# Reordered drain of the last two blocks in the token phase, across ScalarE, TensorE and VectorE

A Trainium2 kernel in raw Bass, reviewed for correctness before it was run.

## The reference

~~~python
import numpy as np
import jax
import jax.numpy as jnp
def _softmax(x, axis=-1):
    return jax.nn.softmax(x, axis=axis)
def _gelu(x):
    return jax.nn.gelu(x, approximate=True)
def _silu(x):
    return jax.nn.silu(x)
def _sigmoid(x):
    return jax.nn.sigmoid(x)
def _layernorm(x, axis=-1, eps=1e-05):
    m = jnp.mean(x, axis=axis, keepdims=True)
    v = jnp.var(x, axis=axis, keepdims=True)
    return (x - m) / jnp.sqrt(v + eps)
def _scatter_add(tgt, idx, src, axis=0):
    return tgt.at[idx].add(src)
def _segment_sum(src, seg, n):
    return jax.ops.segment_sum(src, seg, n)
kernel_name = 'mk_seq_preln_d1_jaxref_r2_c3e78d'
def setup_inputs(seed: int=0):
    np.random.seed(seed)
    _w = jnp.asarray
    def _L0_attn_setup():
        import jax, jax.numpy as jnp
        import numpy as np
        DIM, H, C = (512, 16, 64)
        D = DIM // H
        GATE_HID = 16
        key = jax.random.key(seed)
        ks = jax.random.split(key, 8)
        B, L = (2, 1024)
        def xav(k, fan_in, fan_out):
            return jax.random.normal(k, (fan_in, fan_out), jnp.float32) * np.sqrt(2.0 / (fan_in + fan_out))
        return {'x': jax.random.normal(ks[0], (B, L, DIM), jnp.float32), 'Wq': xav(ks[1], DIM, DIM), 'bq': jnp.zeros((DIM,), jnp.float32), 'Wk': xav(ks[2], DIM, DIM), 'bk': jnp.zeros((DIM,), jnp.float32), 'Wv': xav(ks[3], DIM, DIM), 'bv': jnp.zeros((DIM,), jnp.float32), 'Wg1': xav(ks[4], DIM, GATE_HID), 'bg1': jnp.zeros((GATE_HID,), jnp.float32), 'Wg2': xav(ks[5], GATE_HID, H * D), 'bg2': jnp.zeros((H * D,), jnp.float32)}
    _L0_attn_in = _L0_attn_setup()
    def _L0_ffn_setup():
        import jax, jax.numpy as jnp
        import numpy as np
        B, S, D = (1, 1024, 512)
        E, K, F = (64, 8, 384)
        SF = 384
        C = 256
        ROUTED_SCALE = 1.0
        def _moe_forward(x, router_w, w_gate, w_up, w_down, ws_gate_up, ws_down):
            T = x.shape[0]
            logits = x.astype(jnp.float32) @ router_w.T
            probs = jax.nn.softmax(logits, axis=-1)
            topk_w, topk_ids = jax.lax.top_k(probs, K)
            topk_w = topk_w / jnp.sum(topk_w, axis=-1, keepdims=True)
            topk_w = topk_w.astype(x.dtype)
            N = T * K
            flat_e = topk_ids.reshape(-1)
            flat_w = topk_w.reshape(-1)
            tok = jnp.arange(N) // K
            onehot = flat_e[:, None] == jnp.arange(E)[None, :]
            pos = jnp.cumsum(onehot, axis=0)[jnp.arange(N), flat_e] - 1
            valid = pos < C
            idx = jnp.where(valid, flat_e * C + pos, E * C)
            x_buf = jnp.zeros((E * C + 1, x.shape[1]), x.dtype).at[idx].set(x[tok])
            xb = x_buf[:E * C].reshape(E, C, -1)
            g = jnp.einsum('ecd,edf->ecf', xb, w_gate)
            u = jnp.einsum('ecd,edf->ecf', xb, w_up)
            h = jax.nn.silu(g) * u
            y = jnp.einsum('ecf,efd->ecd', h, w_down).reshape(E * C, -1)
            safe = jnp.where(valid, idx, 0)
            contrib = y[safe] * (flat_w * valid.astype(flat_w.dtype))[:, None]
            routed = jax.ops.segment_sum(contrib, tok, num_segments=T)
            routed = routed * ROUTED_SCALE
            gu = x @ ws_gate_up
            sg, su = (gu[:, :SF], gu[:, SF:])
            shared = jax.nn.silu(sg) * su @ ws_down
            return routed + shared
        key = jax.random.key(seed)
        ks = jax.random.split(key, 7)
        w = 0.02
        return {'hidden_states': jax.random.normal(ks[0], (B, S, D), jnp.float32), 'router_w': jax.random.normal(ks[1], (E, D), jnp.float32) * w, 'w_gate': jax.random.normal(ks[2], (E, D, F), jnp.float32) * w, 'w_up': jax.random.normal(ks[3], (E, D, F), jnp.float32) * w, 'w_down': jax.random.normal(ks[4], (E, F, D), jnp.float32) * w, 'ws_gate_up': jax.random.normal(ks[5], (D, 2 * SF), jnp.float32) * w, 'ws_down': jax.random.normal(ks[6], (SF, D), jnp.float32) * w}
    _L0_ffn_in = _L0_ffn_setup()
    _d = {'L0_attn_x': _L0_attn_in['x'], 'L0_attn_Wq': _L0_attn_in['Wq'], 'L0_attn_bq': _L0_attn_in['bq'], 'L0_attn_Wk': _L0_attn_in['Wk'], 'L0_attn_bk': _L0_attn_in['bk'], 'L0_attn_Wv': _L0_attn_in['Wv'], 'L0_attn_bv': _L0_attn_in['bv'], 'L0_attn_Wg1': _L0_attn_in['Wg1'], 'L0_attn_bg1': _L0_attn_in['bg1'], 'L0_attn_Wg2': _L0_attn_in['Wg2'], 'L0_attn_bg2': _L0_attn_in['bg2'], 'L0_ffn_router_w': _L0_ffn_in['router_w'], 'L0_ffn_w_gate': _L0_ffn_in['w_gate'], 'L0_ffn_w_up': _L0_ffn_in['w_up'], 'L0_ffn_w_down': _L0_ffn_in['w_down'], 'L0_ffn_ws_gate_up': _L0_ffn_in['ws_gate_up'], 'L0_ffn_ws_down': _L0_ffn_in['ws_down']}
    _x0 = _d['L0_attn_x']
    _d['L0_attn_x'] = jax.random.normal(jax.random.fold_in(jax.random.key(seed), 1), (2, 8192, 512), dtype=_x0.dtype)
    del _x0
    return _d
def reference(L0_attn_x, L0_attn_Wq, L0_attn_bq, L0_attn_Wk, L0_attn_bk, L0_attn_Wv, L0_attn_bv, L0_attn_Wg1, L0_attn_bg1, L0_attn_Wg2, L0_attn_bg2, L0_ffn_router_w, L0_ffn_w_gate, L0_ffn_w_up, L0_ffn_w_down, L0_ffn_ws_gate_up, L0_ffn_ws_down):
    def _L0_attn_ref(x, Wq, bq, Wk, bk, Wv, bv, Wg1, bg1, Wg2, bg2):
        import jax, jax.numpy as jnp
        import numpy as np
        DIM, H, C = (512, 16, 64)
        D = DIM // H
        GATE_HID = 16
        B, L, dim = x.shape
        pad = -L % C
        if pad:
            x = jnp.pad(x, ((0, 0), (0, pad), (0, 0)))
        Lp = L + pad
        def proj(W, b):
            return (x @ W + b).reshape(B, Lp, H, D).transpose(0, 2, 1, 3)
        q, k, v = (proj(Wq, bq), proj(Wk, bk), proj(Wv, bv))
        gate = jax.nn.sigmoid(jax.nn.silu(x @ Wg1 + bg1) @ Wg2 + bg2)
        alpha = 0.9 * gate.reshape(B, Lp, H, D).transpose(0, 2, 1, 3) + 0.1
        Nc = Lp // C
        qc = q.reshape(B, H, Nc, C, D)
        kc = k.reshape(B, H, Nc, C, D)
        vc = v.reshape(B, H, Nc, C, D)
        scores = jnp.einsum('bhncd,bhnkd->bhnck', qc, kc) / np.sqrt(D).astype(np.float32)
        causal = jnp.tril(jnp.ones((C, C), bool))
        scores = jnp.where(causal, scores, -jnp.inf)
        intra = jnp.einsum('bhnck,bhnke->bhnce', jax.nn.softmax(scores, axis=-1), vc)
        intra = intra.reshape(B, H, Lp, D)
        def step(S, inp):
            q_t, k_t, v_t, a_t = inp
            inter_t = jnp.einsum('bhd,bhde->bhe', q_t, S)
            S = a_t[..., None] * S + k_t[..., None] * v_t[..., None, :]
            return (S, inter_t)
        xs = tuple((a.transpose(2, 0, 1, 3) for a in (q, k, v, alpha)))
        S0 = jnp.zeros((B, H, D, D), x.dtype)
        _, inter = jax.lax.scan(step, S0, xs)
        inter = inter.transpose(1, 2, 0, 3)
        out = (inter + intra).transpose(0, 2, 1, 3).reshape(B, Lp, dim)
        return out[:, :L]
    def _L0_ffn_ref(hidden_states, router_w, w_gate, w_up, w_down, ws_gate_up, ws_down):
        import jax, jax.numpy as jnp
        import numpy as np
        B, S, D = (1, 1024, 512)
        E, K, F = (64, 8, 384)
        SF = 384
        C = 256
        ROUTED_SCALE = 1.0
        def _moe_forward(x, router_w, w_gate, w_up, w_down, ws_gate_up, ws_down):
            T = x.shape[0]
            logits = x.astype(jnp.float32) @ router_w.T
            probs = jax.nn.softmax(logits, axis=-1)
            topk_w, topk_ids = jax.lax.top_k(probs, K)
            topk_w = topk_w / jnp.sum(topk_w, axis=-1, keepdims=True)
            topk_w = topk_w.astype(x.dtype)
            N = T * K
            flat_e = topk_ids.reshape(-1)
            flat_w = topk_w.reshape(-1)
            tok = jnp.arange(N) // K
            onehot = flat_e[:, None] == jnp.arange(E)[None, :]
            pos = jnp.cumsum(onehot, axis=0)[jnp.arange(N), flat_e] - 1
            valid = pos < C
            idx = jnp.where(valid, flat_e * C + pos, E * C)
            x_buf = jnp.zeros((E * C + 1, x.shape[1]), x.dtype).at[idx].set(x[tok])
            xb = x_buf[:E * C].reshape(E, C, -1)
            g = jnp.einsum('ecd,edf->ecf', xb, w_gate)
            u = jnp.einsum('ecd,edf->ecf', xb, w_up)
            h = jax.nn.silu(g) * u
            y = jnp.einsum('ecf,efd->ecd', h, w_down).reshape(E * C, -1)
            safe = jnp.where(valid, idx, 0)
            contrib = y[safe] * (flat_w * valid.astype(flat_w.dtype))[:, None]
            routed = jax.ops.segment_sum(contrib, tok, num_segments=T)
            routed = routed * ROUTED_SCALE
            gu = x @ ws_gate_up
            sg, su = (gu[:, :SF], gu[:, SF:])
            shared = jax.nn.silu(sg) * su @ ws_down
            return routed + shared
        b, s, d = hidden_states.shape
        x = hidden_states.reshape(-1, d)
        out = _moe_forward(x, router_w, w_gate, w_up, w_down, ws_gate_up, ws_down)
        return out.reshape(b, s, d)
    x = L0_attn_x
    x = x + _L0_attn_ref(_layernorm(x, axis=-1), L0_attn_Wq, L0_attn_bq, L0_attn_Wk, L0_attn_bk, L0_attn_Wv, L0_attn_bv, L0_attn_Wg1, L0_attn_bg1, L0_attn_Wg2, L0_attn_bg2)
    x = x + _L0_ffn_ref(_layernorm(x, axis=-1), L0_ffn_router_w, L0_ffn_w_gate, L0_ffn_w_up, L0_ffn_w_down, L0_ffn_ws_gate_up, L0_ffn_ws_down)
    return x
_drawn_inputs = setup_inputs
def setup_inputs(seed=0):
    import zlib
    import numpy as np
    out = dict(_drawn_inputs(seed))
    spreads = {'L0_attn_bq': (0.0, 0.1),
     'L0_attn_bk': (0.0, 0.1),
     'L0_attn_bv': (0.0, 0.1),
     'L0_attn_bg1': (0.0, 0.8),
     'L0_attn_bg2': (0.0, 0.1)}
    factors = {'L0_ffn_router_w': 8.0,
     'L0_ffn_w_gate': 8.0,
     'L0_ffn_w_up': 8.0,
     'L0_ffn_w_down': 8.0,
     'L0_ffn_ws_gate_up': 8.0,
     'L0_ffn_ws_down': 8.0}
    for name, (base, spread) in spreads.items():
        noise = np.random.default_rng([zlib.crc32(name.encode()), seed]).standard_normal(out[name].shape)
        drawn = base * np.exp(spread * noise) if base else spread * noise
        out[name] = jnp.asarray(drawn.astype(out[name].dtype))
    for name, factor in factors.items():
        out[name] = (out[name] * factor).astype(out[name].dtype)
    return out
~~~

## The kernel before

This version passed the check below.

Parts that the change does not touch are left out, as marked.

~~~python
import math
from contextlib import ExitStack
import concourse.bass as bass
from concourse import mybir
ACT = mybir.ActivationFunctionType
ALU = mybir.AluOpType
AX = mybir.AxisListType
f32, f32r, bf16, i32 = mybir.dt.float32, mybir.dt.float32r, mybir.dt.bfloat16, mybir.dt.int32
P = 128
DIM = 512
KC = DIM // P
H, D = 16, 32
C = 64
HC = C // 2
GH = 16
COPIES = (0, 32, 64)
GP = 128
BATCH, LEN = 2, 8192
NTOK = BATCH * LEN
TB = 256
NT = TB // P
NS = TB // HC
PAD = HC + 1
NCH = TB // C
NBLK = NTOK // TB
E, TOPK, CAP = 64, 8, 256
F = 384
FC = F // P
SLOTS = E * CAP
ST = CAP // P
ROW = DIM + E
EPS = 1e-5
SCALE = 1.0 / math.sqrt(D)
NEG = -3.0e38
NOWHERE = 32768
GB = 4
WPART = KC * F
WCOLS = 3 * WPART
AHEAD = 4
EARLY = (slice(0, AHEAD + 1), slice(AHEAD + 1, E))
PIECES = ([slice(i * WPART // 2, (i + 1) * WPART // 2) for i in range(4)]
          + [slice(2 * WPART + i * DIM, 2 * WPART + (i + 1) * DIM) for i in range(FC)])
JOBS = {
# ... lines 44 to 46 left out
ORDER = list(JOBS)
# ... lines 48 to 73 left out
def layer_kernel(nc, x, Wq, bq, Wk, bk, Wv, bv, Wg1, bg1, Wg2, bg2, router_w, w_gate, w_up, w_down,
# ... lines 75 to 78 left out
    norm_dram = nc.dram_tensor("norm_rows", (NTOK, ROW), f32, kind="Internal").ap()
    norm_rows = norm_dram.rearrange("(n t p) d -> n p t d", t=NT, p=P)
    counts_dram = nc.dram_tensor("token_counts", (E * NBLK, TB), bf16, kind="Internal").ap()
    ends_dram = nc.dram_tensor("block_ends", (E, NBLK), f32, kind="Internal").ap()
# ... lines 83 to 88 left out
def phase_tokens(nc, x_rows, Wq, bq, Wk, bk, Wv, bv, Wg1, bg1, Wg2, bg2, router_w, ws_gate_up,
                 ws_down, out_rows, norm_rows, counts_dram, ends_dram):
    ctx = ExitStack()
    with ctx:
        def sb(name, shape, dt=f32):
            return ctx.enter_context(nc.sbuf_tensor(name, shape, dt))
        def sem(name):
            return ctx.enter_context(nc.semaphore(name))
# ... lines 97 to 118 left out
        X = [sb(f"X{i}", [P, NT, DIM]) for i in range(2)]
# ... lines 120 to 124 left out
        XN = sb("XN", [P, NT, DIM])
        XT = [sb(f"XT{i}", [P, KC, TB], f32r) for i in "hl"]
        XB = [sb(f"XB{i}", [P, KC, TB], f32r) for i in "hl"]
# ... lines 128 to 131 left out
        AL = sb("AL", [P, KC, NS * PAD])
        PV = sb("PV", [P, KC * NS, HC // 2])
        RI = sb("RI", [P, KC, TB])
        r_mid = sb("r_mid", [P, KC * NCH])
        QT = [sb(f"QT{i}", [P, KC, TB]) for i in range(2)]
        KT = [sb(f"KT{i}", [P, KC, TB]) for i in range(2)]
        QD = sb("QD", [P, KC, TB])
        KD = RI
        FS = [sb(f"FS{i}", [P, KC, NCH, 2]) for i in range(2)]
        FX = [sb(f"FX{i}", [P, KC, NCH - 1]) for i in range(2)]
        V = sb("V", [P, NT, DIM])
        KTok = sb("KTok", [P, NT, DIM])
        S = sb("S", [P, KC, D])
        U = sb("U", [P, KC, D])
        R = sb("R", [P, NCH, KC, D])
        MX = [sb(f"MX{i}", [P, 8]) for i in range(2)]
        PR = [sb(f"PR{i}", [P, 8, C]) for i in range(2)]
        SU = [sb(f"SU{i}", [P, 8]) for i in range(2)]
        RU = [sb(f"RU{i}", [P, 8]) for i in range(2)]
        AM = [sb(f"AM{i}", [P, 4, P]) for i in range(2)]
        WT = [sb(f"WT{i}", [P, 4, P]) for i in range(2)]
# ... lines 153 to 158 left out
        XR = sb("XR", [P, NT, ROW])
        LT = sb("LT", [2 * E, TB])
        LG = sb("LG", [P, NT, E])
        rmx = sb("rmx", [P, NT])
        PB = sb("PB", [P, NT, E])
# ... lines 164 to 166 left out
        RP = sb("RP", [P, NT, E])
        M = sb("M", [P, NT, E], bf16)
        PW = sb("PW", [P, NT, E])
        CT = [sb(f"CT{i}", [E, TB], bf16) for i in range(2)]
        ends = sb("ends", [E, NBLK + 1])
        TG = sb("TG", [P, TB])
        WG = sb("WG", [P, TB])
        HT = [sb(f"HT{i}", [P, FC, TB], f32r) for i in "hl"]
        bank = [ctx.enter_context(nc.psum_tensor(f"bank{i}", [P, 512], f32)) for i in range(GB)]
        sa = ctx.enter_context(nc.psum_tensor("sa", [P, 2, 512], f32))
        pt_bank = ctx.enter_context(nc.psum_tensor("pt_bank", [P, 512], f32))
        ot_bank = ctx.enter_context(nc.psum_tensor("ot_bank", [P, 512], f32))
# ... lines 179 to 266 left out
        READ = {"DK": (dk_used, 0), "G1": (g1_tanh, 1),
# ... lines 268 to 273 left out
        XT_BANK = (sa[:, 0, :], pt_bank[:, :])
        S_COLS, A_COLS = slice(0, 4 * C), slice(4 * C, 8 * C)
        COUNTS = ot_bank[0:E, 2 * P:2 * P + TB]
# ... lines 277 to 293 left out
        WEIGHT_DMAS = 5 + 3 * len(COPIES)
# ... lines 295 to 448 left out
        def _(act):
# ... lines 450 to 490 left out
            def ktok_evac(t, k):
                act.wait_ge(ktok_filled.sem, t.value(ktok_filled, k))
                act.wait_ge(dk_filled.sem, t.value(dk_filled, back=1))
                nc.scalar.activation(KTok[:, k, :], bank_of(f"KTok{k}")[:, :], ACT.Copy,
                                     scale=math.sqrt(D)).then_inc(ktok_ready.sem, 1)
            def exp(t, u):
                b = u % 2
                act.wait_ge(max_ready.sem, t.value(max_ready, u))
# ... lines 499 to 551 left out
            def step(t):
# ... lines 553 to 556 left out
                ot(t, 0)
                exp(t, 2)
                ot(t, 1)
                exp(t, 3)
                ot(t, 2)
                k_evac(n, 0)
# ... lines 563 to 565 left out
                x2t(t, 0)
                x2t(t, 1)
                lt(t)
                gu(t, 0)
                ktok_evac(n, 0)
                ktok_evac(n, 1)
                router_exp(t)
                hidden_high(t, 0)
                normalise(m)
                gu(t, 1)
                xt_evac(m, 0)
                hidden_high(t, 1)
                xt_evac(m, 1)
                gu(t, 2)
                exp(n, 0)
                gate1(m)
                hidden_high(t, 2)
                q_evac(m, 0)
                s1_high(m)
                exp(n, 1)
                gate2(m, 0)
            normalise(Turn(0, 0))
            xt_evac(Turn(0, 0), 0)
            xt_evac(Turn(0, 0), 1)
            gate1(Turn(0, 0))
            q_evac(Turn(0, 0), 0)
            s1_high(Turn(0, 0))
            gate2(Turn(0, 0), 0)
            gate2(Turn(0, 0), 1)
            alpha(Turn(0, 0))
            k_evac(Turn(0, 0), 0)
            k_evac(Turn(0, 0), 1)
            q_evac(Turn(0, 0), 1)
            ktok_evac(Turn(0, 0), 0)
            ktok_evac(Turn(0, 0), 1)
            normalise(Turn(0, 1))
            xt_evac(Turn(0, 1), 0)
            xt_evac(Turn(0, 1), 1)
            exp(Turn(0, 0), 0)
            gate1(Turn(0, 1))
            q_evac(Turn(0, 1), 0)
            s1_high(Turn(0, 1))
            exp(Turn(0, 0), 1)
            gate2(Turn(0, 1), 0)
            with act.Fori(0, 31) as pair:
                for odd in range(2):
                    step(Turn(pair, odd))
            gate2(Turn(0, 63), 1)
            alpha(Turn(0, 63))
            ot(Turn(0, 62), 0)
            exp(Turn(0, 62), 2)
            ot(Turn(0, 62), 1)
            exp(Turn(0, 62), 3)
            ot(Turn(0, 62), 2)
            k_evac(Turn(0, 63), 0)
            k_evac(Turn(0, 63), 1)
            ot(Turn(0, 62), 3)
            q_evac(Turn(0, 63), 1)
            x2t(Turn(0, 62), 0)
            x2t(Turn(0, 62), 1)
            lt(Turn(0, 62))
            gu(Turn(0, 62), 0)
            ktok_evac(Turn(0, 63), 0)
            ktok_evac(Turn(0, 63), 1)
            router_exp(Turn(0, 62))
            hidden_high(Turn(0, 62), 0)
            gu(Turn(0, 62), 1)
            hidden_high(Turn(0, 62), 1)
            gu(Turn(0, 62), 2)
            exp(Turn(0, 63), 0)
            hidden_high(Turn(0, 62), 2)
            exp(Turn(0, 63), 1)
            ot(Turn(0, 63), 0)
            exp(Turn(0, 63), 2)
            ot(Turn(0, 63), 1)
            exp(Turn(0, 63), 3)
            ot(Turn(0, 63), 2)
            ot(Turn(0, 63), 3)
            x2t(Turn(0, 63), 0)
            x2t(Turn(0, 63), 1)
            lt(Turn(0, 63))
            gu(Turn(0, 63), 0)
            router_exp(Turn(0, 63))
            hidden_high(Turn(0, 63), 0)
            gu(Turn(0, 63), 1)
            hidden_high(Turn(0, 63), 1)
            gu(Turn(0, 63), 2)
            hidden_high(Turn(0, 63), 2)
        @block.tensor
        def _(pe):
            seen = []
            def take(job, t):
                for name, at in jobs_back(job):
                    if t.next(at).exists:
                        ev, k = READ[name]
                        pe.wait_ge(ev.sem, t.next(at).value(ev, k))
                        break
                return bank_of(job)
            def split_product(out, stationary, moving, first=True, last=True):
                (sh, sl), (mh, ml) = stationary, moving
                nc.tensor.matmul(out, sh, mh, start=first, stop=False)
                nc.tensor.matmul(out, sh, ml, start=False, stop=False)
                return nc.tensor.matmul(out, sl, mh, start=False, stop=last)
            def both(pair, *at):
                return [p[at] for p in pair]
            ALL = slice(None)
            def xt(t, k):
                b = XT_BANK[k]
                pe.wait_ge(xn_ready.sem, t.value(xn_ready))
                if k == 0:
                    pe.wait_ge(a_masked.sem, t.next(-1).value(a_masked, 0))
                for a in range(2):
                    for tile in range(NT):
                        last = nc.tensor.transpose(b[:, a * TB + tile * P:a * TB + (tile + 1) * P],
                                                   XN[:, tile, (2 * k + a) * P:(2 * k + a + 1) * P], ident[:, :])
                last.then_inc(xt_filled.sem, 1)
            def gate1(t):
                b = take("G1", t)
                pe.wait_ge(xl_ready.sem, t.value(xl_ready))
                for c in range(KC):
                    last = split_product(b[0:GP, 0:TB], both(wg1, ALL, c, ALL), both(XT, ALL, c, ALL), c == 0, c == KC - 1)
                last.then_inc(g1_filled.sem, 1)
            def gate2(t, k):
                b = take("G2a" if k == 0 else "G2b", t)
                pe.wait_ge(s1_ready.sem, t.value(s1_ready))
                for a in range(2):
                    m = 2 * k + a
                    last = nc.tensor.matmul(b[:, a * TB:(a + 1) * TB], wg2[:, m * P:(m + 1) * P], sg[:, :], start=True, stop=True)
                last.then_inc(g2_filled.sem, 1)
            def project(t, k, w, filled, names, parts=(0, 1)):
                b = take(names[k], t) if 0 in parts else bank_of(names[k])
                for a in parts:
                    m = 2 * k + a
                    for c in range(KC):
                        last = split_product(b[:, a * TB:(a + 1) * TB], both(w, ALL, c, slice(m * P, (m + 1) * P)),
                                             both(XT, ALL, c, ALL), c == 0, c == KC - 1)
                if 1 in parts:
                    last.then_inc(filled.sem, 1)
            def values(t, tile, chunks=range(KC)):
                b = take(f"V{tile}", t) if 0 in chunks else bank_of(f"V{tile}")
                for c in chunks:
                    last = split_product(b[:, :], both(XT, ALL, c, slice(tile * P, (tile + 1) * P)), both(wv, ALL, c, ALL),
                                         c == 0, c == KC - 1)
                if KC - 1 in chunks:
                    last.then_inc(v_filled.sem, 1)
            def ktok(t, tile):
# ... lines 712 to 716 left out
            def state_updates(t, odd):
# ... lines 718 to 733 left out
                last.then_inc(dk_filled.sem, 1)
            def scores(t, u):
                tile, half = divmod(u, 2)
                q, k, qd, kd = QT[t.buf], KT[t.buf], QD, KD
# ... lines 738 to 772 left out
            def turn_probs(t, u):
# ... lines 774 to 780 left out
                last.then_inc(pt_filled.sem, 1)
            def outputs(t, u):
                tile, half = divmod(u, 2)
                pe.wait_ge(w_ready.sem, t.value(w_ready, u))
# ... lines 785 to 857 left out
            def gate_up(t, m):
# ... lines 859 to 864 left out
                last.then_inc(gu_filled.sem, 1)
            def down(t, tile, parts=range(FC)):
                b = take(f"DN{tile}", t) if 0 in parts else bank_of(f"DN{tile}")
                for m in parts:
# ... lines 869 to 881 left out
            def step(t):
                n = t.next()
                m = t.next(2)
                scores(t, 3)
                project(n, 0, wk, k_filled, ("Ka", "Kb"), parts=(0,))
                outputs(t, 1)
                project(n, 0, wk, k_filled, ("Ka", "Kb"), parts=(1,))
                turn_probs(t, 2)
                turn_out(t, 0)
                project(n, 1, wk, k_filled, ("Ka", "Kb"), parts=(0,))
                project(n, 1, wq, q_filled, ("Qa", "Qb"), parts=(0,))
                outputs(t, 2)
                turn_probs(t, 3)
                project(n, 1, wk, k_filled, ("Ka", "Kb"), parts=(1,))
                outputs(t, 3)
                values(n, 0, chunks=(0,))
                turn_out(t, 1)
# ... lines 899 to 909 left out
                turn_logits(t)
                scores(n, 0)
                ktok(n, 0)
                ktok(n, 1)
# ... lines 914 to 919 left out
                gate_up(t, 2)
                scores(n, 1)
                gate1(m)
                project(m, 0, wq, q_filled, ("Qa", "Qb"))
                down(t, 0, (0, 1))
                turn_probs(n, 0)
                scores(n, 2)
                gate2(m, 0)
                gate2(m, 1)
                down(t, 0, (2,))
                outputs(n, 0)
                down(t, 1, (0, 1))
                down(t, 1, (2,))
                turn_probs(n, 1)
            xt(Turn(0, 0), 0)
            xt(Turn(0, 0), 1)
            gate1(Turn(0, 0))
            project(Turn(0, 0), 0, wq, q_filled, ("Qa", "Qb"))
            gate2(Turn(0, 0), 0)
            gate2(Turn(0, 0), 1)
            project(Turn(0, 0), 0, wk, k_filled, ("Ka", "Kb"))
            project(Turn(0, 0), 1, wk, k_filled, ("Ka", "Kb"), parts=(0,))
            project(Turn(0, 0), 1, wq, q_filled, ("Qa", "Qb"), parts=(0,))
            project(Turn(0, 0), 1, wk, k_filled, ("Ka", "Kb"), parts=(1,))
            values(Turn(0, 0), 0, chunks=(0,))
            project(Turn(0, 0), 1, wq, q_filled, ("Qa", "Qb"), parts=(1,))
            values(Turn(0, 0), 1, chunks=(0, 1))
            values(Turn(0, 0), 0, chunks=(1, 2))
            values(Turn(0, 0), 1, chunks=(2,))
            values(Turn(0, 0), 0, chunks=(3,))
            values(Turn(0, 0), 1, chunks=(3,))
            scores(Turn(0, 0), 0)
            ktok(Turn(0, 0), 0)
            ktok(Turn(0, 0), 1)
            state_updates(Turn(0, 0), 0)
            xt(Turn(0, 1), 0)
            xt(Turn(0, 1), 1)
            state_updates(Turn(0, 0), 1)
            scores(Turn(0, 0), 1)
            gate1(Turn(0, 1))
            project(Turn(0, 1), 0, wq, q_filled, ("Qa", "Qb"))
            turn_probs(Turn(0, 0), 0)
            scores(Turn(0, 0), 2)
            gate2(Turn(0, 1), 0)
            gate2(Turn(0, 1), 1)
            outputs(Turn(0, 0), 0)
            turn_probs(Turn(0, 0), 1)
            with nc.Fori(0, 24, 8, engines=[pe.engine], hint_back_edge=True) as pair:
                for odd in range(16):
                    step(Turn(pair, odd))
            for odd in range(48, 62):
                step(Turn(0, odd))
            scores(Turn(0, 62), 3)
            project(Turn(0, 63), 0, wk, k_filled, ("Ka", "Kb"), parts=(0,))
            outputs(Turn(0, 62), 1)
            project(Turn(0, 63), 0, wk, k_filled, ("Ka", "Kb"), parts=(1,))
            turn_probs(Turn(0, 62), 2)
            turn_out(Turn(0, 62), 0)
            project(Turn(0, 63), 1, wk, k_filled, ("Ka", "Kb"), parts=(0,))
            project(Turn(0, 63), 1, wq, q_filled, ("Qa", "Qb"), parts=(0,))
            outputs(Turn(0, 62), 2)
            turn_probs(Turn(0, 62), 3)
            project(Turn(0, 63), 1, wk, k_filled, ("Ka", "Kb"), parts=(1,))
            outputs(Turn(0, 62), 3)
            values(Turn(0, 63), 0, chunks=(0,))
            turn_out(Turn(0, 62), 1)
            project(Turn(0, 63), 1, wq, q_filled, ("Qa", "Qb"), parts=(1,))
            values(Turn(0, 63), 1, chunks=(0, 1))
            values(Turn(0, 63), 0, chunks=(1, 2))
            x2t(Turn(0, 62), 0)
            x2t(Turn(0, 62), 1)
            values(Turn(0, 63), 1, chunks=(2,))
            values(Turn(0, 63), 0, chunks=(3,))
            values(Turn(0, 63), 1, chunks=(3,))
            router_high(Turn(0, 62))
            router_low(Turn(0, 62))
            gate_up(Turn(0, 62), 0)
            turn_logits(Turn(0, 62))
            scores(Turn(0, 63), 0)
            ktok(Turn(0, 63), 0)
            ktok(Turn(0, 63), 1)
            gate_up(Turn(0, 62), 1)
            state_updates(Turn(0, 63), 0)
            state_updates(Turn(0, 63), 1)
            positions(Turn(0, 62))
            gate_up(Turn(0, 62), 2)
            scores(Turn(0, 63), 1)
            down(Turn(0, 62), 0, (0, 1))
            turn_probs(Turn(0, 63), 0)
            scores(Turn(0, 63), 2)
            down(Turn(0, 62), 0, (2,))
            outputs(Turn(0, 63), 0)
            down(Turn(0, 62), 1, (0, 1))
            down(Turn(0, 62), 1, (2,))
            turn_probs(Turn(0, 63), 1)
            scores(Turn(0, 63), 3)
            outputs(Turn(0, 63), 1)
            turn_probs(Turn(0, 63), 2)
            turn_out(Turn(0, 63), 0)
            outputs(Turn(0, 63), 2)
            turn_probs(Turn(0, 63), 3)
            outputs(Turn(0, 63), 3)
            turn_out(Turn(0, 63), 1)
            x2t(Turn(0, 63), 0)
            x2t(Turn(0, 63), 1)
            router_high(Turn(0, 63))
            router_low(Turn(0, 63))
            gate_up(Turn(0, 63), 0)
            turn_logits(Turn(0, 63))
            gate_up(Turn(0, 63), 1)
            positions(Turn(0, 63))
            gate_up(Turn(0, 63), 2)
            down(Turn(0, 63), 0, (0, 1))
            down(Turn(0, 63), 0, (2,))
            down(Turn(0, 63), 1, (0, 1))
            down(Turn(0, 63), 1, (2,))
        @block.vector
        def _(dve):
            LINKS = 34
            links = [0, None]
            def link(ins):
                ins.then_inc(dve_chain, 1)
                links[0] += 1
                t = links[1]
                dve.wait_ge(dve_chain, links[0] if t is None else t.pair * (2 * LINKS) + (START + t.odd * LINKS + links[0]))
            v = nc.vector
            def bc(ap, n):
                return ap.unsqueeze(2).to_broadcast([ap.shape[0], ap.shape[1], n])
            def mid(ap, n):
                return ap.unsqueeze(1).to_broadcast([ap.shape[0], n, ap.shape[1]])
            def segs(ap):
                return ap.rearrange("p c (s t) -> p (c s) t", t=HC)
            def norm1(t):
                dve.wait_ge(x_loaded.sem, t.value(x_loaded))
                for k in range(NT):
                    ins = v.bn_stats(st1[:, k, :], X[t.buf][:, k, :])
                link(ins)
                apart(dve, dve_apart)
                for k in range(NT):
                    ins = v.bn_aggr(mv1[:, k, :], st1[:, k, :])
                link(ins)
                v.tensor_scalar(ve1[:, :], mv1[:, :, 1], EPS, None, ALU.add).then_inc(var1_ready.sem, 1)
            def shift1(t):
                dve.wait_ge(rstd1_ready.sem, t.value(rstd1_ready))
                dve.wait_ge(xn_ready.sem, t.value(xn_ready, back=1))
                v.scalar_tensor_tensor(sh1[:, :], mv1[:, :, 0], -1.0, rs1[:, :], ALU.mult, ALU.mult).then_inc(shift1_ready.sem, 1)
            running = AL[:, :, :].rearrange("p c (s t) -> p (c s) t", t=PAD)
            def silu1(t):
                dve.wait_ge(g1_tanh.sem, t.value(g1_tanh))
                dve.wait_ge(s1h_ready.sem, t.value(s1h_ready, back=1))
                dve.wait_ge(qd_ready.sem, t.value(qd_ready, back=1))
                link(v.memset(running[:, :, 0:1], 0.0))
                v.scalar_tensor_tensor(s1[:, :], t1[:, :], 1.0, z1[:, :], ALU.add, ALU.mult).then_inc(s1_made.sem, 1)
            def s1_low(t):
                dve.wait_ge(s1h_ready.sem, t.value(s1h_ready))
                v.tensor_tensor(sg[32:64, :], s1[32:64, :], sg[32:64, :].bitcast(f32), ALU.subtract).then_inc(s1_ready.sem, 1)
            def decays(t):
                dve.wait_ge(al_ready.sem, t.value(al_ready))
                for m in range(KC):
                    ins = v.tensor_tensor_scan(AL[:, m, :], AL[:, m, :], seg_start[:, :], 0.0, ALU.mult, ALU.add)
                link(ins)
            def products(t):
                v.tensor_copy(FS[t.buf][:, :, :, :].rearrange("p c n a -> p (c n a)"), running[:, :, HC]).then_inc(fs_ready.sem, 1)
                dve.wait_ge(qd_ready.sem, t.value(qd_ready, back=1))
                v.tensor_tensor(PV[:, :, :], running[:, :, 1:HC // 2 + 1], running[:, :, HC:HC // 2:-1], ALU.mult)
                dve.wait_ge(fs_ready.sem, t.value(fs_ready))
                link(v.tensor_tensor(FX[t.buf][:, :, :], FS[t.buf][:, :, 0:NCH - 1, 1], FS[t.buf][:, :, 1:NCH, 0], ALU.mult))
            def inverse(t, k):
# ... lines 1088 to 1093 left out
            def values(t, k):
# ... lines 1095 to 1098 left out
                v.tensor_tensor(V[:, k, :], bank_of(f"V{k}")[:, :], bvb[:, :], ALU.add).then_inc(v_ready.sem, 1)
            def state(t, chunks):
                dve.wait_ge(dk_filled.sem, t.value(dk_filled))
                dve.wait_ge(ot_filled.sem, t.value(ot_filled, back=1))
                for c in chunks:
# ... lines 1104 to 1113 left out
                    else:
                        link(ins)
                        v.tensor_tensor(R[:, c + 1, :, :], U[:, :, :], bc(FX[t.buf][:, :, c], D),
                                        ALU.mult).then_inc(r_ready.sem, 1)
            def scores_part(t, u):
                b = u % 2
                dve.wait_ge(scored.sem, t.value(scored, u))
# ... lines 1121 to 1127 left out
                v.tensor_reduce(MX[b][:, :], PR[b][:, :, :], AX.X, ALU.max, negate=True).then_inc(max_ready.sem, 1)
            def decay_part(t, u):
                b = u % 2
                dve.wait_ge(scored.sem, t.value(scored, u))
                later = decay_mask[:, 0:C].unsqueeze(1).unsqueeze(1).to_broadcast([P, 2, 4, C])
                v.tensor_tensor(AM[b][:, :, :].rearrange("p n (x k) -> p x n k", x=2),
                                sa[:, :, A_COLS].rearrange("p x (n k) -> p x n k", k=C), later,
                                ALU.mult).then_inc(a_masked.sem, 1)
            def softmax_b(t, u):
                b = u % 2
                dve.wait_ge(exped.sem, t.value(exped, u))
# ... lines 1139 to 1211 left out
            def hidden(t, m):
# ... lines 1213 to 1216 left out
                v.scalar_tensor_tensor(WG[:, :], WG[:, :], 0.5, b[:, TB:2 * TB], ALU.mult, ALU.mult).then_inc(gu_ready.sem, 1)
            def hidden_low(t, m):
                dve.wait_ge(hh_ready.sem, t.value(hh_ready, m))
                dve.wait_ge(gu_ready.sem, t.value(gu_ready, m))
# ... lines 1221 to 1243 left out
            def step(t):
                n = t.next()
                m = t.next(2)
                softmax_b(t, 2)
                products(n)
                decay_part(t, 3)
                weights(t, 2)
                residual(t, 0)
                softmax_b(t, 3)
                inverse(n, 0)
                weights(t, 3)
# ... lines 1255 to 1267 left out
                shift1(m)
                scores_part(n, 0)
                decay_part(n, 0)
                route_b(t)
                hidden_low(t, 0)
                hidden(t, 1)
                xt_low(m, 0)
                state(n, (0, 1))
                xt_low(m, 1)
                route_rows(t)
                scores_part(n, 1)
                hidden_low(t, 1)
                hidden(t, 2)
                state(n, (2,))
                silu1(m)
                softmax_b(n, 0)
                decay_part(n, 1)
                state(n, (3,))
                hidden_low(t, 2)
                s1_low(m)
                route_c(t)
                weights(n, 0)
                scores_part(n, 2)
                decay_part(n, 2)
                total(t, 0)
                softmax_b(n, 1)
                decays(m)
                weights(n, 1)
                total(t, 1)
                scores_part(n, 3)
            norm1(Turn(0, 0))
            shift1(Turn(0, 0))
            xt_low(Turn(0, 0), 0)
            xt_low(Turn(0, 0), 1)
            silu1(Turn(0, 0))
            s1_low(Turn(0, 0))
            decays(Turn(0, 0))
            products(Turn(0, 0))
            inverse(Turn(0, 0), 0)
            inverse(Turn(0, 0), 1)
            values(Turn(0, 0), 0)
            values(Turn(0, 0), 1)
            norm1(Turn(0, 1))
            shift1(Turn(0, 1))
            scores_part(Turn(0, 0), 0)
            decay_part(Turn(0, 0), 0)
            xt_low(Turn(0, 1), 0)
            state(Turn(0, 0), (0, 1))
            xt_low(Turn(0, 1), 1)
            scores_part(Turn(0, 0), 1)
            state(Turn(0, 0), (2,))
            silu1(Turn(0, 1))
            softmax_b(Turn(0, 0), 0)
            decay_part(Turn(0, 0), 1)
            state(Turn(0, 0), (3,))
            s1_low(Turn(0, 1))
            weights(Turn(0, 0), 0)
            scores_part(Turn(0, 0), 2)
            decay_part(Turn(0, 0), 2)
            softmax_b(Turn(0, 0), 1)
            decays(Turn(0, 1))
            weights(Turn(0, 0), 1)
            scores_part(Turn(0, 0), 3)
            START = links[0]
            with nc.Fori(0, 31, engines=[dve.engine], hint_back_edge=True) as pair:
                for odd in range(2):
                    links[0], links[1] = 0, Turn(pair, odd)
                    step(Turn(pair, odd))
                    assert links[0] == LINKS, links[0]
            links[0], links[1] = START + 62 * LINKS, None
            softmax_b(Turn(0, 62), 2)
            products(Turn(0, 63))
            decay_part(Turn(0, 62), 3)
            weights(Turn(0, 62), 2)
            residual(Turn(0, 62), 0)
            softmax_b(Turn(0, 62), 3)
            inverse(Turn(0, 63), 0)
            weights(Turn(0, 62), 3)
            inverse(Turn(0, 63), 1)
            variance2(Turn(0, 62), 0)
            residual(Turn(0, 62), 1)
            variance2(Turn(0, 62), 1)
            norm2(Turn(0, 62), 0)
            norm2(Turn(0, 62), 1)
            x2t_low(Turn(0, 62), 0)
            x2t_low(Turn(0, 62), 1)
            values(Turn(0, 63), 0)
            values(Turn(0, 63), 1)
            route_a(Turn(0, 62))
            hidden(Turn(0, 62), 0)
            scores_part(Turn(0, 63), 0)
            decay_part(Turn(0, 63), 0)
            route_b(Turn(0, 62))
            hidden_low(Turn(0, 62), 0)
            hidden(Turn(0, 62), 1)
            state(Turn(0, 63), (0, 1))
            route_rows(Turn(0, 62))
            scores_part(Turn(0, 63), 1)
            hidden_low(Turn(0, 62), 1)
            hidden(Turn(0, 62), 2)
            state(Turn(0, 63), (2,))
            softmax_b(Turn(0, 63), 0)
            decay_part(Turn(0, 63), 1)
            state(Turn(0, 63), (3,))
            hidden_low(Turn(0, 62), 2)
            route_c(Turn(0, 62))
            weights(Turn(0, 63), 0)
            scores_part(Turn(0, 63), 2)
            decay_part(Turn(0, 63), 2)
            total(Turn(0, 62), 0)
            softmax_b(Turn(0, 63), 1)
            weights(Turn(0, 63), 1)
            total(Turn(0, 62), 1)
            scores_part(Turn(0, 63), 3)
            softmax_b(Turn(0, 63), 2)
            decay_part(Turn(0, 63), 3)
            weights(Turn(0, 63), 2)
            residual(Turn(0, 63), 0)
            softmax_b(Turn(0, 63), 3)
            weights(Turn(0, 63), 3)
            variance2(Turn(0, 63), 0)
            residual(Turn(0, 63), 1)
            variance2(Turn(0, 63), 1)
            norm2(Turn(0, 63), 0)
            norm2(Turn(0, 63), 1)
            x2t_low(Turn(0, 63), 0)
            x2t_low(Turn(0, 63), 1)
            route_a(Turn(0, 63))
            hidden(Turn(0, 63), 0)
            route_b(Turn(0, 63))
            hidden_low(Turn(0, 63), 0)
            hidden(Turn(0, 63), 1)
            route_rows(Turn(0, 63))
            hidden_low(Turn(0, 63), 1)
            hidden(Turn(0, 63), 2)
            hidden_low(Turn(0, 63), 2)
            route_c(Turn(0, 63))
            total(Turn(0, 63), 0)
            total(Turn(0, 63), 1)
def phase_experts(nc, w_gate, w_up, w_down, out_flat, norm_dram, counts_dram, ends_dram):
    ctx = ExitStack()
    with ctx:
        def sb(name, shape, dt=f32):
            return ctx.enter_context(nc.sbuf_tensor(name, shape, dt))
        def sem(name):
            return ctx.enter_context(nc.semaphore(name))
        ident = sb("ident2", [P, P])
        tokens = sb("tokens", [P, E + AHEAD, ST], i32)
        ENDS = sb("ENDS", [P, E, NBLK])
        PAST = sb("PAST", [P, E, NBLK], bf16)
        slot_no = sb("slot_no", [P, ST])
        first_row = sb("first_row", [P, E + AHEAD])
        blocks = sb("blocks", [P, E + AHEAD, ST])
        count_rows = sb("count_rows", [P, E + AHEAD, ST], i32)
        first_token = sb("first_token", [P, E + AHEAD, ST])
        count_at = [sb(f"count_at{i}", [P, ST], i32) for i in range(2)]
        CR = [sb(f"CR{i}", [P, ST, TB], bf16) for i in range(2)]
        BELOW = sb("BELOW", [P, ST, TB], bf16)
        in_block = sb("in_block", [P, ST])
        WS = [sb(f"WS{i}", [P, WCOLS]) for i in range(2)]
        WH = [sb(f"WH{i}", [P, WCOLS], f32r) for i in range(2)]
        WL = [sb(f"WL{i}", [P, WCOLS], f32r) for i in range(2)]
        XG = [sb(f"XG{i}", [P, ST, ROW + 1]) for i in range(2)]
        XH = [sb(f"XH{i}", [P, KC, CAP], f32r) for i in range(2)]
        XL = [sb(f"XL{i}", [P, KC, CAP], f32r) for i in range(2)]
        row_at = [sb(f"row_at{i}", [P, ST], i32) for i in range(2)]
        sum_at = [sb(f"sum_at{i}", [P, ST], i32) for i in range(2)]
        WC = [sb(f"WC{i}", [P, ST]) for i in range(2)]
        OG = [sb(f"OG{i}", [P, ST, DIM]) for i in range(2)]
        TG = sb("TGe", [P, CAP])
        WG = sb("WGe", [P, CAP])
        HF = sb("HF", [P, FC, CAP])
        HH = sb("HH", [P, FC, CAP], f32r)
        HL = sb("HL", [P, FC, CAP], f32r)
        bank = [ctx.enter_context(nc.psum_tensor(f"ebank{i}", [P, 512], f32)) for i in range(7)]
        TURN, HID, DOWN = (0, 1), (2, 3, 4), (5, 6)
        primed = []
        def event(name, n=1, ahead=1):
            primed.append(Event(sem(name), n, ahead * n))
            return primed[-1]
        ident_made = sem("ident_made")
        ends_in = [sem(f"ends_in{i}") for i in range(2)]
        slots_numbered = sem("slots_numbered")
# ... lines 1451 to 1678 left out
        def _(dve):
# ... lines 1680 to 1725 left out
            def xl(t):
                for k in range(ST):
                    dve.wait_ge(xh_ready.sem, t.value(xh_ready, k))
                    part = slice(k * P, (k + 1) * P)
                    v.tensor_tensor(XL[t.buf][:, :, part], bank[TURN[k]][:, :].rearrange("p (c s) -> p c s", c=KC),
                                    XH[t.buf][:, :, part].bitcast(f32), ALU.subtract).then_inc(xl_ready.sem, 1)
            def hidden_low(t, m):
                dve.wait_ge(hh_ready.sem, t.value(hh_ready, m))
                if m == 0:
# ... lines 1735 to 1745 left out
            with dve.Fori(0, E // 2) as pair:
                for odd in range(2):
                    t = Turn(pair, odd)
                    for m in range(FC):
# ... lines 1750 to 1757 left out
                        if m < 2:
                            split_low(t.next(), 2 * m)
                        hidden_low(t, m)
                        if m < 2:
                            split_low(t.next(), 2 * m + 1)
# ... lines 1763 to 1767 left out
_INS = ['L0_attn_x', 'L0_attn_Wq', 'L0_attn_bq', 'L0_attn_Wk', 'L0_attn_bk', 'L0_attn_Wv', 'L0_attn_bv',
        'L0_attn_Wg1', 'L0_attn_bg1', 'L0_attn_Wg2', 'L0_attn_bg2', 'L0_ffn_router_w', 'L0_ffn_w_gate',
        'L0_ffn_w_up', 'L0_ffn_w_down', 'L0_ffn_ws_gate_up', 'L0_ffn_ws_down']
def kernel(**inputs):
# ... lines 1772 to 1777 left out
    for name in _INS:
        a = _np.ascontiguousarray(inputs[name])
        arrays[f"in_{name}_dram"] = a
        args.append(nc.dram_tensor(f"in_{name}_dram", a.shape, _mybir.dt.from_np(a.dtype), kind="ExternalInput").ap())
    out = nc.dram_tensor("out_0_dram", (BATCH, LEN, DIM), _mybir.dt.float32, kind="ExternalOutput").ap()
# ... lines 1783 to 1786 left out
~~~

## The change

The token phase is software-pipelined by hand, and after its loops each engine runs a straight-line tail for turns 62 and 63. The change reorders that tail so that turn 63's score, softmax and transpose chain starts earlier, with turn 62's down projections filling TensorE while VectorE and ScalarE work on the softmax. The last state updates and `hidden_low(Turn(0, 62), 2)` move off the critical path, `scores(Turn(0, 63), 3)` is issued before the second transpose, and `exp(Turn(0, 63), 2)` no longer queues behind `ot(Turn(0, 63), 0)`. The arithmetic and the loop bodies are unchanged.

~~~diff
--- before.py
+++ after.py
@@ -634,10 +634,10 @@
             gu(Turn(0, 62), 2)
             exp(Turn(0, 63), 0)
             hidden_high(Turn(0, 62), 2)
             exp(Turn(0, 63), 1)
+            exp(Turn(0, 63), 2)
             ot(Turn(0, 63), 0)
-            exp(Turn(0, 63), 2)
             ot(Turn(0, 63), 1)
             exp(Turn(0, 63), 3)
             ot(Turn(0, 63), 2)
             ot(Turn(0, 63), 3)
@@ -1003,17 +1003,17 @@
             state_updates(Turn(0, 63), 1)
             positions(Turn(0, 62))
             gate_up(Turn(0, 62), 2)
             scores(Turn(0, 63), 1)
-            down(Turn(0, 62), 0, (0, 1))
             turn_probs(Turn(0, 63), 0)
             scores(Turn(0, 63), 2)
+            down(Turn(0, 62), 0, (0, 1))
             down(Turn(0, 62), 0, (2,))
-            outputs(Turn(0, 63), 0)
             down(Turn(0, 62), 1, (0, 1))
             down(Turn(0, 62), 1, (2,))
+            outputs(Turn(0, 63), 0)
+            scores(Turn(0, 63), 3)
             turn_probs(Turn(0, 63), 1)
-            scores(Turn(0, 63), 3)
             outputs(Turn(0, 63), 1)
             turn_probs(Turn(0, 63), 2)
             turn_out(Turn(0, 63), 0)
             outputs(Turn(0, 63), 2)
@@ -1361,22 +1361,22 @@
             hidden_low(Turn(0, 62), 0)
             hidden(Turn(0, 62), 1)
             state(Turn(0, 63), (0, 1))
             route_rows(Turn(0, 62))
-            scores_part(Turn(0, 63), 1)
             hidden_low(Turn(0, 62), 1)
             hidden(Turn(0, 62), 2)
-            state(Turn(0, 63), (2,))
+            scores_part(Turn(0, 63), 1)
+            decay_part(Turn(0, 63), 1)
             softmax_b(Turn(0, 63), 0)
-            decay_part(Turn(0, 63), 1)
-            state(Turn(0, 63), (3,))
-            hidden_low(Turn(0, 62), 2)
             route_c(Turn(0, 62))
             weights(Turn(0, 63), 0)
+            hidden_low(Turn(0, 62), 2)
             scores_part(Turn(0, 63), 2)
             decay_part(Turn(0, 63), 2)
+            state(Turn(0, 63), (2,))
+            state(Turn(0, 63), (3,))
+            softmax_b(Turn(0, 63), 1)
             total(Turn(0, 62), 0)
-            softmax_b(Turn(0, 63), 1)
             weights(Turn(0, 63), 1)
             total(Turn(0, 62), 1)
             scores_part(Turn(0, 63), 3)
             softmax_b(Turn(0, 63), 2)
~~~

## The check

The check is the build for the chip, then a run in the instruction-level simulator with its race detector on. The run must end, and the outputs must be finite and agree with the reference within bounds. The ways it can end:

A. it passes
B. a data race: two accesses to the same memory (SBUF, PSUM or DRAM) that nothing orders, a PSUM bank conflict among them
C. a semaphore race: a wait that different increments can meet, or an increment or clear that is not ordered with a wait and can change what the wait sees
D. deadlock or hang: instructions wait on each other for ever, whether the build finds the cycle, the simulator stops, or the run times out
E. NaN or inf turns up in an output or on the way
F. wrong values: finite, but they differ from the reference by more than the check allows
G. a read of memory that was never written or still holds another tile's data, or an access out of bounds
H. the build refuses the kernel: no space, an operand or instruction that the hardware rules do not allow, or a check of the builder such as low-precision accumulation
I. the chip stops the program with an error

## The review, before the run

Only straight-line code after the loops moves, and every moved call still appears exactly once. Increment totals are therefore unchanged. Within each event the order also holds: `scored`, `max_ready`, `a_masked`, `exped`, `w_ready`, `pt_filled` and `ot_filled` still rise in order of u on their single engine. `link` counts and waits in place (`links[0] += 1`, then the wait), so the `dve_chain` values follow the new order. The `LINKS` assert covers only the loop.

**Deadlock, followed across the engines**
- VectorE now runs `hidden(62,2)` before `scores_part(63,1)`. TensorE has `gate_up(62,2)` before `scores(63,1)`, and ScalarE reaches `gu(62,2)` without needing turn 63's u=1.
- `softmax_b(63,0)` needs `exp(63,0)`, whose maximum was posted earlier. `weights(63,0)` needs `turn_probs(63,0)`, which now stands ahead of the down projections.
- `hidden_low(62,2)` now follows `weights(63,0)`. Its consumer `down(62,0,(2,))` comes after `turn_probs(63,0)`, so there is no cycle.
- `state(63,(3,))`, which releases DK, now waits behind `scores_part(63,2)`. If DN0 reuses DK's bank, `down(62,0)` waits on `dk_used`, but `scores(63,2)` is already issued by then. GU2 cannot be waiting on that release: the old tail also put it behind `scores(63,1)`, which follows `gate_up(62,2)`, and would have hung.
- `exp(63,2)` before `ot(63,0)` needs `scores_part(63,2)`, then `scores(63,2)`, then `decay_part(63,1)`. None of them needs `outputs(63,0)` or `ot(63,0)`.
- `scores(63,3)` needs `decay_part(63,2)`, which on VectorE comes before `weights(63,1)`, the first call there that needs the later `turn_probs(63,1)`.
- `total(62,0)` and `total(62,1)` need down projections that now finish before `outputs(63,0)`.

**Buffers used again**
- `PR[0]`, `MX[0]`, `SU[0]`: `scores_part(63,2)` follows `softmax_b(63,0)` and `weights(63,0)`. The second must wait for the transpose that read `PR[0]`. `max_ready(63,2)` passes this order to `exp(63,2)`.
- `PR[1]`: `weights(63,1)` still precedes `scores_part(63,3)`.
- `AM`: `decay_part(63,1)` comes after `weights(62,3)`, `decay_part(63,2)` after `weights(63,0)`, and `decay_part(63,3)` after `weights(63,1)`.
- `pt_bank`: each `turn_probs(63,u+1)` still follows `outputs(63,u)`, which waits for `w_ready`.
- `ot_bank`: `COUNTS` shares this bank with the outputs. `route_c(62)` stays ahead of `weights(63,0)`, so `w_ready` orders its read before the write of `outputs(63,0)`.
- `WG`: it holds m=2 from `hidden(62,2)` until `hidden_low(62,2)`, with no other `hidden` between them.
- `HT` low: the old tail already ran `down(62,0,(2,))` with nothing else covering `hidden_low(62,2)`, so `down` must carry its own wait.
- `R`: tile 0 needs chunks 0 and 1, made by `state(63,(0,1))` before `weights(63,0)`. `R[3]` is written before `weights(63,2)`, and the wait on `ot_filled` with `back=1` guards against turn 62's reads.
- Job banks: the order of `take` calls is the same, because scores, transposes and outputs use `sa`, `pt_bank` and `ot_bank`.

**Doubtful places**
- The least trusted is `scores(63,3)` ahead of `turn_probs(63,1)`. In the loop that transpose waits for `softmax_b(n,1)`, which follows `decay_part(n,2)`, so the loop order alone would protect `sa`. The waits of `scores` are not shown. For u=2 the loop gives no such cover (`softmax_b(n,0)` precedes `decay_part(n,1)`), so a wait on the preceding `a_masked` must exist there. A general wait for u-1 is the natural form and covers u=3.
- `state(63,(2,))` and `state(63,(3,))` are now adjacent, so chunk 3 reads `R[3]` just after it is written. Chunks 0 and 1 already run back to back in the same loop and need the same guard.

Shapes, dtypes, access patterns and numerics are untouched, and no read comes before its first write.

A 90%, B 4%, C 1%, D 2%, E 0.5%, F 1%, G 0.5%, H 0.5%, I 0.5%

Forecast: A

## The result

The version passed the check. It also gave the right result on a Trainium2 chip.

## An earlier try

An earlier version of this change deadlocked:

~~~text
DeadlockException: Deadlock detected!
simulate(): machine quiescent with 8 timeline(s) still parked — deadlock:
  core 0 I-1021: parked on SemWait { wait: SyncWait { sync_type: semaphore, id: 158, ant_name: Some("ot_filled"), wait_mode: sem_ge_imm, wait_value: Some(259), wait_reg: None }, receive_overhead_ns: 4 }
  core 0 I-154: parked on SemWait { wait: SyncWait { sync_type: semaphore, id: 184, ant_name: Some("out_ready"), wait_mode: sem_ge_imm, wait_value: Some(128), wait_reg: None }, receive_overhead_ns: 0 }
  core 0 I-26092: parked on SemWait { wait: SyncWait { sync_type: semaphore, id: 156, ant_name: Some("w_ready"), wait_mode: sem_ge_imm, wait_value: Some(259), wait_reg: None }, receive_overhead_ns: 12 }
  core 0 I-27394: parked on SemWait { wait: SyncWait { sync_type: semaphore, id: 116, ant_name: Some("out_stored"), wait_mode: sem_ge_imm, wait_value: Some(1024), wait_reg: None }, receive_overhead_ns: 7 }
  core 0 I-27397: parked on DeviceAcquire { device: Engine { engine: DVE, component: WAIT_STAGE }, role: OTHER, parts: DeviceParts { mask: 65535, mode: 0 } }
[cut]
~~~

From that version to this one:

~~~diff
--- before.py
+++ after.py
@@ -631,20 +631,20 @@
             hidden_high(Turn(0, 62), 0)
             gu(Turn(0, 62), 1)
             hidden_high(Turn(0, 62), 1)
             gu(Turn(0, 62), 2)
             exp(Turn(0, 63), 0)
             hidden_high(Turn(0, 62), 2)
             exp(Turn(0, 63), 1)
             exp(Turn(0, 63), 2)
             ot(Turn(0, 63), 0)
+            ot(Turn(0, 63), 1)
             exp(Turn(0, 63), 3)
-            ot(Turn(0, 63), 1)
             ot(Turn(0, 63), 2)
             ot(Turn(0, 63), 3)
             x2t(Turn(0, 63), 0)
             x2t(Turn(0, 63), 1)
             lt(Turn(0, 63))
             gu(Turn(0, 63), 0)
             router_exp(Turn(0, 63))
             hidden_high(Turn(0, 63), 0)
             gu(Turn(0, 63), 1)
@@ -1001,28 +1001,28 @@
             gate_up(Turn(0, 62), 1)
             state_updates(Turn(0, 63), 0)
             state_updates(Turn(0, 63), 1)
             positions(Turn(0, 62))
             gate_up(Turn(0, 62), 2)
             scores(Turn(0, 63), 1)
             turn_probs(Turn(0, 63), 0)
             scores(Turn(0, 63), 2)
             down(Turn(0, 62), 0, (0, 1))
+            down(Turn(0, 62), 0, (2,))
+            down(Turn(0, 62), 1, (0, 1))
+            down(Turn(0, 62), 1, (2,))
             outputs(Turn(0, 63), 0)
             scores(Turn(0, 63), 3)
             turn_probs(Turn(0, 63), 1)
-            down(Turn(0, 62), 0, (2,))
             outputs(Turn(0, 63), 1)
+            turn_probs(Turn(0, 63), 2)
             turn_out(Turn(0, 63), 0)
-            down(Turn(0, 62), 1, (0, 1))
-            turn_probs(Turn(0, 63), 2)
             outputs(Turn(0, 63), 2)
-            down(Turn(0, 62), 1, (2,))
             turn_probs(Turn(0, 63), 3)
             outputs(Turn(0, 63), 3)
             turn_out(Turn(0, 63), 1)
             x2t(Turn(0, 63), 0)
             x2t(Turn(0, 63), 1)
             router_high(Turn(0, 63))
             router_low(Turn(0, 63))
             gate_up(Turn(0, 63), 0)
             turn_logits(Turn(0, 63))
@@ -1356,42 +1356,42 @@
             route_a(Turn(0, 62))
             hidden(Turn(0, 62), 0)
             scores_part(Turn(0, 63), 0)
             decay_part(Turn(0, 63), 0)
             route_b(Turn(0, 62))
             hidden_low(Turn(0, 62), 0)
             hidden(Turn(0, 62), 1)
             state(Turn(0, 63), (0, 1))
             route_rows(Turn(0, 62))
-            scores_part(Turn(0, 63), 1)
             hidden_low(Turn(0, 62), 1)
             hidden(Turn(0, 62), 2)
-            state(Turn(0, 63), (2,))
+            scores_part(Turn(0, 63), 1)
+            decay_part(Turn(0, 63), 1)
             softmax_b(Turn(0, 63), 0)
-            decay_part(Turn(0, 63), 1)
-            state(Turn(0, 63), (3,))
             route_c(Turn(0, 62))
             weights(Turn(0, 63), 0)
+            hidden_low(Turn(0, 62), 2)
             scores_part(Turn(0, 63), 2)
             decay_part(Turn(0, 63), 2)
-            hidden_low(Turn(0, 62), 2)
+            state(Turn(0, 63), (2,))
+            state(Turn(0, 63), (3,))
             softmax_b(Turn(0, 63), 1)
+            total(Turn(0, 62), 0)
             weights(Turn(0, 63), 1)
+            total(Turn(0, 62), 1)
             scores_part(Turn(0, 63), 3)
+            softmax_b(Turn(0, 63), 2)
             decay_part(Turn(0, 63), 3)
-            total(Turn(0, 62), 0)
-            softmax_b(Turn(0, 63), 2)
+            weights(Turn(0, 63), 2)
             residual(Turn(0, 63), 0)
-            weights(Turn(0, 63), 2)
             softmax_b(Turn(0, 63), 3)
+            weights(Turn(0, 63), 3)
             variance2(Turn(0, 63), 0)
-            total(Turn(0, 62), 1)
-            weights(Turn(0, 63), 3)
             residual(Turn(0, 63), 1)
             variance2(Turn(0, 63), 1)
             norm2(Turn(0, 63), 0)
             norm2(Turn(0, 63), 1)
             x2t_low(Turn(0, 63), 0)
             x2t_low(Turn(0, 63), 1)
             route_a(Turn(0, 63))
             hidden(Turn(0, 63), 0)
             route_b(Turn(0, 63))
~~~

## Which parts matter

Each of these was run through the same check:

- the change without its part at lines 638 to 639 (from `ot(Turn(0, 63), 0)`) of the kernel before: passed the check
- the change without its part at lines 1007 to 1015 (from `down(Turn(0, 62), 0, (0, 1))`) of the kernel before: passed the check
- the change without its part at lines 1365 to 1378 (from `scores_part(Turn(0, 63), 1)`) of the kernel before: passed the check

## Why

Most function bodies are left out, so the edges below come from call order, printed waits and the earlier try.

**What the earlier try shows.** Its log has `w_ready` parked at 259, `ot_filled` at 259, `out_ready` at 128 and `out_stored` at 1024. 64 turns of 4 `w_ready` increments make 256, so the count must start above zero. If each event starts one turn ahead (4, 4, 2 and 16), the values read as follows:
- `w_ready` 259 is u=2 of turn 63: 4 + 63·4 + 3.
- `ot_filled` 259 is likewise the third output of turn 63.
- `out_ready` 128 is the second total of turn 62: 2 + 62·2 + 2.
- `out_stored` 1024 is the store of turn 62: 16 + 63·16.

This fits the earlier try's order. VectorE there ran `residual(Turn(0, 63), 0)`, then `weights(Turn(0, 63), 2)`, and only later `total(Turn(0, 62), 1)`. TensorE had `down(Turn(0, 62), 1, (2,))` after `outputs(Turn(0, 63), 2)`.

The likely chain is that `residual(63,0)` waits for turn 62's store. That store waits for `total(62,1)`, which stands below the residual in the same in-order stream. I-27397, queued for the DVE wait stage close behind I-27394, supports placing the `out_stored` wait on VectorE. TensorE at `outputs(63,2)` and ScalarE at `ot(63,2)` are then held up behind it.

**Why this version has no such cycle.** On VectorE `total(Turn(0, 62), 1)` comes before `scores_part(Turn(0, 63), 3)`, so well above `residual(Turn(0, 63), 0)`. On TensorE every `down(Turn(0, 62), ...)` comes before `outputs(Turn(0, 63), 0)`.

By this reading neither move would have been enough alone, with the rest of the earlier try's order kept. With only the downs moved, the residual would still wait for a store whose total stands below it. With only the total lifted above the residual, it would wait for `down(62,1,(2,))`. That stood behind `outputs(63,2)`, which needs `weights(63,2)` below the total (not run).

The downs can move up because, of turn 63's `weights` calls, only `weights(63,0)` stands before `hidden_low(Turn(0, 62), 2)`. That call needs `turn_probs(Turn(0, 63), 0)`, which TensorE now issues before the first down. Putting `hidden_low(62,2)` below `weights(63,1)` would probably hang: `down(62,0,(2,))` would wait for it ahead of `turn_probs(63,1)` (not run).

**The other risky places.**
- `scores(Turn(0, 63), 3)` now precedes `turn_probs(63,1)`. The reads of `sa` that must come first are in `scores_part(63,2)` and `decay_part(63,2)`. Both stand before `weights(63,1)` on VectorE, so they need nothing from the later transpose. The wait inside `scores` is left out; the race detector reported nothing.
- `exp(Turn(0, 63), 2)` before `ot(63,0)` needs `scores_part(63,2)`, which needs no output of turn 63. The earlier try had the same pair and, by the reading above, reached `ot(63,2)`, so ScalarE's order was probably not what stopped it.
- `COUNTS` lies in `ot_bank`. `route_c(62)` stays before `weights(63,0)`, whose `w_ready` gates `outputs(63,0)`.

**The parts left out.** Each of the three parts can be dropped alone and the check still passes. So, under this check, no engine's part of the change has to be present for the other two parts to pass.

The evidence does not settle which smallest set of moves in the earlier try's repair was enough, nor which exact lines hold the `out_stored` and `out_ready` waits.

## On a chip

This version also gave the right result on a Trainium2 chip, by the stated result. In general a simulator pass leaves timing open: the Trainium skill's page "PSUM — Partial Sum Buffer" says that two engines on one bank and quadrant at the same time are not stalled but raise an error and can return wrong data. One correct chip run agrees with the waits being sufficient here but does not prove every interleaving.

## The review in hindsight

The forecast was right. The deciding step was following the engines together, above all "`total(62,0)` and `total(62,1)` need down projections that now finish before `outputs(63,0)`" and the note that `hidden_low(62,2)` follows `weights(63,0)`, whose `turn_probs(63,0)` stands ahead of the downs. The first is an order that the earlier try had differently; the second the earlier try already had.

One gap is real. The deadlock section stopped at the totals and never went on to the store and to `residual(Turn(0, 63), 0)`, the chain in which the earlier try most likely hung. The waits there are in lines left out, so their values could not be checked. The printed call order still shows `total(62,1)` above `residual(63,0)`, as in the loop, where `total(t, 1)` is the last call but one of a step and `residual(t, 0)` comes in the next. One sentence saying that this order is kept would have closed it.

The place given the least trust, `scores(63,3)` before `turn_probs(63,1)`, held. The argument from u=2 that a wait must exist inside `scores` was an inference about hidden code, and it was marked as such.

## What to carry to other kernels

When the drain of a hand-pipelined kernel is reordered, follow each result out through its store and back to the next turn that reuses the buffer. A wait on a DMA can close a cycle inside a single engine's own stream. Filler work such as a down projection must sit before any wait on its own engine that the consumer's engine satisfies only after that consumer. In a deadlock log, subtract the starting count and divide by increments per turn: the quotient counts whole turns and the remainder counts increments into the next, so that each parked value names a turn and a call.
